# A change to a kernel

A Trainium2 kernel in Tile. Each change is traced through the code before it is run; then its result is given, and at the end why.

## The inputs

The reference program's inputs, by name, type and shape:

~~~text
x: float32 [16, 1024, 32, 32]
L0_conv_w_conv1: float32 [256, 1024]
L0_conv_bn1_s: float32 [256]
L0_conv_bn1_b: float32 [256]
L0_conv_wq: float32 [256, 256]
L0_conv_bnq_s: float32 [256]
L0_conv_bnq_b: float32 [256]
L0_conv_wk: float32 [256, 256]
L0_conv_bnk_s: float32 [256]
L0_conv_bnk_b: float32 [256]
L0_conv_wv: float32 [256, 256]
L0_conv_bnv_s: float32 [256]
L0_conv_bnv_b: float32 [256]
L0_conv_pos_h: float32 [256, 3, 1]
L0_conv_pos_w: float32 [256, 1, 3]
L0_conv_bnatt_s: float32 [256]
L0_conv_bnatt_b: float32 [256]
L0_conv_w_conv3: float32 [1024, 256]
L0_conv_bn3_s: float32 [1024]
L0_conv_bn3_b: float32 [1024]
L1_conv_w1: float32 [256, 1024, 1, 1]
L1_conv_w2: float32 [256, 256, 3, 3]
L1_conv_w3: float32 [1024, 256, 1, 1]
L1_conv_g1: float32 [256]
L1_conv_b1: float32 [256]
L1_conv_m1: float32 [256]
L1_conv_v1: float32 [256]
L1_conv_g2: float32 [256]
L1_conv_b2: float32 [256]
L1_conv_m2: float32 [256]
L1_conv_v2: float32 [256]
L1_conv_g3: float32 [1024]
L1_conv_b3: float32 [1024]
L1_conv_m3: float32 [1024]
L1_conv_v3: float32 [1024]
~~~

## The kernel

This version passes the check below. Parts that the changes do not touch are left out, as marked.

~~~python
from contextlib import ExitStack
import concourse.bass as bass
import concourse.tile as tile
from concourse import mybir
from concourse._compat import with_exitstack
from concourse.ap import AP
F32 = mybir.dt.float32
AF = mybir.ActivationFunctionType
ALU = mybir.AluOpType
AX = mybir.AxisListType
P = 128
B, C, H, W = 16, 1024, 32, 32
HW = H * W
WID = 256
NC = C // P
NW = WID // P
HALF = HW // 2
HROWS = H // 2
KK = 9
HEAD_DIM = 8
EPS = 1e-5
RELU = AF.Relu
CHUNKS = 8
NJ = 4
JROWS = H // NJ
JPIX = JROWS * W
PW = W + 2
HALO = (JROWS + 2) * PW
NPOS = 4
G = P // HEAD_DIM
NH = NW * G
NI = 6
NK = 4
TR = H // 4
TILES = TR * TR
_PARAMS = [
# ... lines 37 to 48 left out
_COL = {}
_NPAR = 0
# ... lines 51 to 53 left out
_NBN = NW + NW + NC
@with_exitstack
def sa_bottleneck_kernel(ctx: ExitStack, tc: tile.TileContext, x, w1t, wqkvt, w3t, u1t, u2t, u3t, params, out):
    nc = tc.nc
    ctx.enter_context(tc.manual_schedule())
    const = ctx.enter_context(tc.tile_pool(name="const", bufs=1))
    wpool = ctx.enter_context(tc.tile_pool(name="wpool", bufs=6))
    xpool = ctx.enter_context(tc.tile_pool(name="xpool", bufs=CHUNKS))
    hpool = ctx.enter_context(tc.tile_pool(name="hpool", bufs=5))
    apool = ctx.enter_context(tc.tile_pool(name="apool", bufs=1))
    ppool = ctx.enter_context(tc.tile_pool(name="ppool", bufs=4))
    zpool = ctx.enter_context(tc.tile_pool(name="zpool", bufs=3))
    psum = ctx.enter_context(tc.tile_pool(name="psum", bufs=4, space=bass.MemoryType.PSUM))
    dram = ctx.enter_context(tc.tile_pool(name="dram", bufs=1, space=bass.MemoryType.DRAM))
    par = const.tile([P, _NPAR], F32, tag="par", name="par")
    nc.scalar.dma_start(par, params)
    uw = dram.tile([NI, 3, P, NW, 2, WID], F32, tag="uw", name="uw")
    ws = dram.tile([2, 2, P, NW, C // 2], F32, tag="ws", name="ws")
    COLUMNS = (1, 3, 2, 4, 0, 5)
    ROWS = ((1, 2), (3, 4), (0, 5))
    queue, pieces, last_use = [], {}, {}
    def source(name, half):
        if name[0] == "U":
            return uw[int(name[1]), half]
        if name in ("w3", "u3"):
            return ws[name == "u3", half]
        if name[1] == "1":
            src = {"w1": w1t, "u1": u1t}[name].rearrange("(c p) n -> p c n", p=P)
            return src[:, half * NC // 2 : (half + 1) * NC // 2]
        at = {"wqk": slice(0, 2 * WID), "wv": slice(2 * WID, 3 * WID)}[name]
        return wqkvt.rearrange("(c p) n -> p c n", p=P)[:, :, at]
    def more_weights():
        if not queue:
            return
        key = name, of, half = queue.pop(0)
        t = wpool.tile([P, HW], F32, tag="w", name=f"{name}{half}_{of[0]}")
        src = source(name, half)
        n, k = src.shape[-1], 1
        for d in src.shape[1:-1]:
            k *= d
        view = t[:, : k * n].rearrange("p (c n) -> p c n", n=n)
        if len(src.shape) == 4:
            view = t.rearrange("p (m j o) -> p m j o", m=NW, j=2)
        if of[1] == 0 and name == "w1":
            for c in range(k):
                nc.sync.dma_start(view[:, c], src[:, c])
        else:
            nc.sync.dma_start(view, src)
        pieces[key] = view
    def done_with(key):
        if last_use[key] == now[0]:
            more_weights()
    now = [0]
    def col(name, j, n=1):
        return par[:, _COL[name] + j : _COL[name] + j + n]
    def bn_block(name):
        return par[:, _COL[name] : _COL[name] + _NBN]
    bn_inv = const.tile([P, _NBN], F32, tag="bn_inv", name="bn_inv")
    bn_sh = const.tile([P, _NBN], F32, tag="bn_sh", name="bn_sh")
    bn_a = const.tile([P, _NBN], F32, tag="bn_a", name="bn_a")
    bn_r = const.tile([P, _NBN], F32, tag="bn_r", name="bn_r")
    bn_t = const.tile([P, _NBN], F32, tag="bn_t", name="bn_t")
# ... lines 116 to 125 left out
    members = const.tile([P, G], F32, tag="members", name="members")
# ... lines 127 to 137 left out
    offsets = const.tile([P, NW, NPOS], F32, tag="offsets", name="offsets")
    pos = const.tile([P, NW, G, NPOS], F32, tag="pos", name="pos")
    for n in range(NW):
        for half, name in enumerate(("L0_conv_pos_h", "L0_conv_pos_w")):
# ... lines 142 to 153 left out
    ones = const.tile([P, P], F32, tag="ones", name="ones")
    nc.gpsimd.memset(ones, 1.0)
    eye = const.tile([P, P], F32, tag="eye", name="eye")
# ... lines 157 to 159 left out
    kp = const.tile([P, NW, H + 2, PW], F32, tag="kp", name="kp")
    nc.gpsimd.memset(kp, 0.0)
    vh = const.tile([P, NW * (H + 2), PW], F32, tag="vh", name="vh")
    scaled = {}
    def load_scaled():
        rooms = vh.rearrange("p r w -> p (r w)"), hpool.tile([P, 2 * HW], F32, tag="h", name="scaled")
        for which, src in enumerate((w3t, u3t)):
            for half in range(2):
                at = rooms[which][:, half * HW :][:, :HW].rearrange("p (n o) -> p n o", n=NW)
                nc.scalar.dma_start(at, src.rearrange("(n p) o -> p n o", p=P)[:, :, halves(half)])
                scaled[which, half] = at
    def clear_hidden():
        nc.gpsimd.memset(vh, 0.0)
    def scale_weights(which):
        scale = (col("L0_conv_bn3_s", 0, NC), bn_inv[:, 2 * NW : 2 * NW + NC])[which]
        row = psum.tile([P, C], F32, tag="ps", name="row")
        diag = ppool.tile([P, 2 * HW], F32, tag="t", name="diag")[:, :C]
        nc.vector.tensor_tensor(
            diag.rearrange("p (o m) -> p o m", m=P),
            eye.unsqueeze(1).to_broadcast([P, NC, P]),
            scale.unsqueeze(2).to_broadcast([P, NC, P]),
            ALU.mult,
        )
        for half in range(2):
            nc.tensor.matmul(row[:, halves(half)], ones, diag[:, halves(half)], start=True, stop=True)
        for half in range(2):
            t = scaled[which, half]
            nc.vector.tensor_tensor(
                t, t, row[:, halves(half)].unsqueeze(1).to_broadcast([P, NW, HALF]), ALU.mult
            )
            nc.sync.dma_start(ws[which, half], t)
    taps = []
    def load_taps():
        n = 3 * WID
        for m, (tag, shape) in enumerate((("e", [P, KK, JPIX]), ("bnv", [P, HEAD_DIM, HALO]))):
            t = apool.tile(shape, F32, tag=tag, name="g").rearrange("p a b -> p (a b)")
            g = [t[:, i * n : (i + 1) * n] for i in range(3)]
            for i in range(3):
                nc.scalar.dma_start(g[i], u2t[m * P : (m + 1) * P, i * n : (i + 1) * n])
            taps.append(g)
    def winograd_weights():
        n = 3 * WID
        one, two, three = (ppool.tile([P, 2 * HW], F32, tag="t", name="g") for _ in range(3))
        def sums(dst, a, s, t0, t1):
            nc.scalar.activation(t0, a[1], AF.Identity, scale=-1 / 6)
            nc.scalar.activation(t1, a[1], AF.Identity, scale=1 / 12)
            nc.vector.tensor_add(s, a[0], a[2])
            for to, op in zip(dst[1:3], (ALU.add, ALU.subtract)):
                nc.vector.scalar_tensor_tensor(to, s, -1 / 6, t0, ALU.mult, op)
            nc.vector.scalar_tensor_tensor(s, a[0], 0.25, a[2], ALU.mult, ALU.add)
            for to, op in zip(dst[3:5], (ALU.add, ALU.subtract)):
                nc.vector.scalar_tensor_tensor(to, s, 1 / 6, t1, ALU.mult, op)
            nc.scalar.activation(dst[0], a[0], AF.Identity, scale=0.25)
            if dst[5] is not None:
                nc.scalar.activation(dst[5], a[2], AF.Identity)
        def along(m, i, row):
            t = hpool.tile([P, 2 * HW], F32, tag="h", name="u")[:, : NI * WID]
            u = t.rearrange("p (j o) -> p j o", j=NI)
            small = three[:, 2 * n :].rearrange("p (j o) -> p j o", o=WID)
            sums(
                [u[:, COLUMNS.index(j)] for j in range(NI)],
                [row[:, j * WID : (j + 1) * WID] for j in range(3)],
                small[:, 0], small[:, 1], one[:, 2 * n : 2 * n + WID],
            )
            nc.sync.dma_start(uw[i, :, :, m].rearrange("k p j o -> p k (j o)"), t.rearrange("p (k n) -> p k n", k=3))
        for m, g in enumerate(taps):
            rows_ = [one[:, :n], one[:, n : 2 * n], two[:, :n], two[:, n : 2 * n], three[:, :n]]
            s = three[:, n : 2 * n]
            t = hpool.tile([P, 2 * HW], F32, tag="h", name="t")
            sums(rows_ + [None], g, s, t[:, :n], t[:, n : 2 * n])
            yield 6.0
            for i, row in enumerate(rows_ + [g[2]]):
                along(m, i, row)
                yield 3.0
    def inside(t, n):
        return t[:, n, 1 : 1 + H, 1 : 1 + W]
    def rows(ap):
        return ap.rearrange("p (r w) -> p r w", w=W)
    def halves(half):
        return slice(half * HALF, (half + 1) * HALF)
    loads, loaded, stored, credits, freed = [], {}, {}, [CHUNKS], []
    def more_loads():
        while credits[0] and loads:
# ... lines 243 to 253 left out
            t = xpool.tile([P, HW], F32, tag="x", name=f"{kind}_{b}_{c}".translate(str.maketrans(" ,", "__", "()")))
            (nc.scalar if kind == "x" and b == 0 else nc.gpsimd).dma_start(t, src)
            loaded[loads.pop(0)] = t
            credits[0] -= 1
    def free(late):
        if late:
            freed.append(1)
            credits[0] += len(freed) - 1
            del freed[1:]
        else:
            credits[0] += 1 + len(freed)
            freed.clear()
        more_loads()
    def piece(name, half):
        return name, owner[now[0], name, half], half
    def reduce_part(c, ps, src, name):
        key = piece(name, c * 2 // NC)
        wt = pieces[key]
        for n in range(NW):
            for half in range(2):
                nc.tensor.matmul(
                    ps[n][:, halves(half)],
                    wt[:, c % (NC // 2), n * P : (n + 1) * P],
                    src[:, halves(half)],
                    start=(c == 0),
                    stop=(c == NC - 1),
                )
        if c % (NC // 2) == NC // 2 - 1:
            done_with(key)
    def two_sums():
        return [psum.tile([P, HW], F32, tag="ps", name="ps") for _ in range(NW)]
    class Expand:
        def __init__(self, name, b, kind, shift):
            self.name, self.b, self.kind, self.shift = name, b, kind, shift
            self.ahead, self.tiles = {}, {}
        def seed(self, o):
            ps = psum.tile([P, HW], F32, tag="ps", name="ps")
            t = self.tiles[o] = loaded.pop((self.kind, self.b, o))
            nc.scalar.activation(ps, t, AF.Identity)
            self.ahead[o] = ps
        def products(self, o):
            key = piece(self.name, o * 2 // NC)
            for half in range(2):
                for n in range(NW):
                    nc.tensor.matmul(
                        self.ahead[o][:, halves(half)],
                        pieces[key][:, n, o % (NC // 2) * P :][:, :P],
                        self.src[:, n, halves(half)],
                        start=False,
                        stop=(n == NW - 1),
                        skip_group_check=True,
                    )
            if o % (NC // 2) == NC // 2 - 1:
                done_with(key)
        def result(self, o, to):
            t = self.tiles.pop(o)
            nc.scalar.activation(t, self.ahead.pop(o), RELU, bias=self.shift(o), scale=1.0)
            nc.scalar.dma_start(to, t)
            return t
    sums = {}
    def expand(name, b):
        if (name, b) not in sums:
            sums[name, b] = (
                Expand(name, b, "s", lambda o: col("L0_conv_bn3_b", o))
                if name == "w3"
                else Expand(name, b, "r", lambda o: bn_sh[:, 2 * NW + o : 2 * NW + o + 1])
            )
        return sums[name, b]
    hidden, projected, attended = {}, {}, {}
    CHUNK, GROUP, RELAY = 3.43, 1.72, 13.0
    def by_quarter(name, b, width, per):
        t = dram.tile([NJ, NW, P * per // HEAD_DIM, width], F32, tag=f"{name}{b}", name=name)
        return t.rearrange("j n c w -> n c j w"), t.rearrange("j n (g d) w -> (j n g) (d w)", d=per)
    def project(b):
        h = hidden.pop(b)
        def conv(which, n):
            ps = psum.tile([P, HW], F32, tag="ps", name="ps")
            name, at = ("wqk", which * WID) if which < 2 else ("wv", 0)
            key, at = piece(name, 0), at + n * P
            for half in range(2):
                for m in range(NW):
                    nc.tensor.matmul(
                        ps[:, halves(half)],
                        pieces[key][:, m, at : at + P],
                        h[:, m, halves(half)],
                        start=(m == 0),
                        stop=(m == NW - 1),
                    )
            if n == NW - 1 and which:
                done_with(key)
            return ps
        def norm(dst, src, name, n, func):
            nc.scalar.activation(
                dst, src, func,
                bias=col(f"L0_conv_{name}_b", n), scale=col(f"L0_conv_{name}_s", n),
            )
        def halo(name, which, func):
            room, backs[name] = by_quarter(name, b, HALO, HEAD_DIM)
            for n in range(NW):
                norm(inside(kp, n), rows(conv(which, n)), name, n, func)
                block = kp[:, n]
                nc.sync.dma_start(
                    room[n], AP(block.tensor, block.offset, [block.ap[0], [JROWS * PW, NJ], [1, HALO]])
                )
                yield CHUNK
        backs = relaid[b] = {}
        q = ppool.tile([P, NW, HW], F32, tag="t", name=f"q_{b}")
        room, backs["q"] = by_quarter("q", b, JPIX, HEAD_DIM)
        for n in range(NW):
            norm(q[:, n, :], conv(0, n), "bnq", n, RELU)
            nc.sync.dma_start(room[n], q[:, n, :].rearrange("p (j w) -> p j w", j=NJ))
            yield CHUNK
        def positions():
            ps = psum.tile([P, HW], F32, tag="ps", name="ps")
            for half in range(2):
                for n in range(NW):
                    nc.tensor.matmul(
                        ps[n * G * NPOS : (n + 1) * G * NPOS, halves(half)],
                        pos[:, n].rearrange("p g t -> p (g t)"),
                        q[:, n, halves(half)],
                        start=True,
                        stop=True,
                    )
            by_offset = q[:, 0, :]
# ... lines 378 to 382 left out
        for n, cost in enumerate(halo("bnk", 1, RELU)):
# ... lines 384 to 392 left out
        for n, cost in enumerate(halo("bnv", 2, AF.Identity)):
# ... lines 394 to 397 left out
    relaid, written, room_for, come = {}, set(), {("qk", 0), ("v", 0)}, {}
    def relay(what, b):
        if not ((what, b) in written and (what, b) in room_for):
            return
        come[what, b] = max(side.vector, side.tensor) if b else side.tensor
        moved, backs = projected.setdefault(b, {}), relaid[b]
        if what == "qk":
            shapes = (("q", "qc", [HEAD_DIM, JPIX]), ("bnk", "bnk", [HEAD_DIM, HALO]), ("pos", "pc", [NPOS, JPIX]))
        else:
            shapes = (("bnv", "bnv", [HEAD_DIM, HALO]),)
        for name, tag, shape in shapes:
            t = apool.tile([P] + shape, F32, tag=tag, name=f"{tag}_{b}")
            nc.gpsimd.dma_start(t.rearrange("p d w -> p (d w)"), backs[name])
            moved[name] = t.rearrange("p d (r w) -> p d r w", w=PW) if shape[1] == HALO else t
    def make_room(what, b):
        room_for.add((what, b))
        relay(what, b)
    def by_row(t):
        return t.rearrange("p d (r w) -> p d r w", w=W)
    def logits(b):
        qc, kc = (projected[b][name] for name in ("q", "bnk"))
        e = apool.tile([P, KK, JPIX], F32, tag="e", name=f"e_{b}")
        for k in range(KK):
            i, j = divmod(k, 3)
            t = ppool.tile([P, HEAD_DIM, JPIX], F32, tag="t", name="prod")
            nc.vector.tensor_tensor(
                by_row(t), by_row(qc), kc[:, :, i : i + JROWS, j : j + W], ALU.mult
            )
            yield 2.3
            nc.vector.tensor_add(t[:, 0:4], t[:, 0:4], t[:, 4:8])
            nc.vector.tensor_add(t[:, 0:2], t[:, 0:2], t[:, 2:4])
            nc.vector.tensor_add(e[:, k, :], t[:, 0], t[:, 1])
            yield 2.4
        pc = projected[b]["pos"]
        by_tap = e.rearrange("p (i j) n -> p i j n", i=3)
        shape = [P, 2, 3, JPIX]
        part = by_tap[:, 0:2]
        nc.vector.tensor_tensor(part, part, pc[:, 0:2].unsqueeze(2).to_broadcast(shape), ALU.add)
        shape = [P, 3, 2, JPIX]
        part = by_tap[:, :, 0:2]
        nc.vector.tensor_tensor(part, part, pc[:, 2:4].unsqueeze(1).to_broadcast(shape), ALU.add)
        yield 3.5
        def tree(op, dst):
            t = ppool.tile([P, 2 * HW], F32, tag="t", name="tree")[:, :HW]
            t = t.rearrange("p (k n) -> p k n", k=4)
            nc.vector.tensor_tensor(t, e[:, 0:4, :], e[:, 4:8, :], op)
            nc.vector.tensor_tensor(t[:, 0:2, :], t[:, 0:2, :], t[:, 2:4, :], op)
            nc.vector.tensor_tensor(dst, t[:, 0, :], t[:, 1, :], op)
            nc.vector.tensor_tensor(dst, dst, e[:, 8, :], op)
        mx = apool.tile([P, JPIX], F32, tag="mx", name="mx")
        tree(ALU.max, mx)
        yield 2.7
        nc.vector.tensor_tensor(e, e, mx.unsqueeze(1).to_broadcast([P, KK, JPIX]), ALU.subtract)
        yield 2.6
        yield None
        nc.scalar.activation(e, e, AF.Exp)
        yield 3.0
        make_room("qk", b + 1)
        se = apool.tile([P, JPIX], F32, tag="mx", name="se")
        tree(ALU.add, se)
        nc.vector.reciprocal(se, se)
        yield 3.9
        weights_of[b] = e, se
    weights_of = {}
    def weighted(b):
        e, se = weights_of.pop(b)
        vc = projected.pop(b)["bnv"]
        acc = ppool.tile([P, HEAD_DIM, JPIX], F32, tag="t", name="acc")
        def term(k, dst):
            i, j = divmod(k, 3)
            nc.vector.tensor_tensor(
                by_row(dst),
                rows(e[:, k, :]).unsqueeze(1).to_broadcast([P, HEAD_DIM, JROWS, W]),
                vc[:, :, i : i + JROWS, j : j + W],
                ALU.mult,
            )
        term(0, acc)
        yield 2.3
        for k in range(1, KK):
            t = ppool.tile([P, HEAD_DIM, JPIX], F32, tag="t", name="term")
            term(k, t)
            nc.vector.tensor_add(acc, acc, t)
            yield 4.6
        nc.vector.tensor_mul(acc, acc, se.unsqueeze(1).to_broadcast([P, HEAD_DIM, JPIX]))
        summed[b], back = by_quarter("a", b, JPIX, HEAD_DIM)
        nc.sync.dma_start(back, acc.rearrange("p d w -> p (d w)"))
        make_room("v", b + 1)
        side.ready[b] = side.vector + 2.3 + RELAY
        fetch_attended()
        yield 2.3
    summed, next_fused = {}, [0]
    def fetch_attended():
        b = next_fused[0]
        if b in summed and b not in attended and b not in relu_done:
            a = attended[b] = hpool.tile([P, NW, HW], F32, tag="h", name=f"a_{b}")
            for n in range(NW):
                nc.sync.dma_start(a[:, n, :].rearrange("p (j w) -> p j w", j=NJ), summed[b][n])
            side.ready[b] = max(side.ready[b], side.tensor + 8.0)
    def finish_attended(b):
        if b in relu_done:
            return
        relu_done.add(b)
        for n in range(NW):
            nc.scalar.activation(
                attended[b][:, n, :], attended[b][:, n, :], RELU,
                bias=col("L0_conv_bnatt_b", n), scale=col("L0_conv_bnatt_s", n),
            )
    relu_done = set()
    def attend(b):
        yield from logits(b)
        yield "v"
        yield from weighted(b)
    forms, form_rooms = {}, {}
    def form_room(b):
        b -= b % NK
        if b not in form_rooms:
            t = dram.tile([NI, 3, P, NK, TILES * NW * 2], F32, tag=f"v{b}", name="v")
            form_rooms[b] = {(i, two): t[i, two] for i in range(NI) for two in range(3)}
        return form_rooms[b]
    def transform(b):
        lines = NW * (H + 2)
        def scaled_sum(to, a, by, b):
            nc.vector.scalar_tensor_tensor(to, a, by, b, ALU.mult, ALU.add)
        def first_two(to, d):
            scaled_sum(to[0], d[2], -4.0, d[4])
            scaled_sum(to[1], d[1], -4.0, d[3])
            nc.vector.tensor_tensor(to[0], to[0], to[1], ALU.add)
            scaled_sum(to[1], to[1], -2.0, to[0])
        def next_two(to, d):
            nc.vector.tensor_tensor(to[0], d[4], d[2], ALU.subtract)
            nc.vector.tensor_tensor(to[1], d[3], d[1], ALU.subtract)
            scaled_sum(to[0], to[1], 2.0, to[0])
            scaled_sum(to[1], to[1], -4.0, to[0])
        def outer_two(to, d):
            for i in range(2):
                scaled_sum(to[i], d[i + 2], -5.0, d[i + 4])
                scaled_sum(to[i], d[i], 4.0, to[i])
        pairs = ((first_two, (1, 2)), (next_two, (3, 4)), (outer_two, (0, 5)))
        t = [ppool.tile([P, 3, TR, lines], F32, tag="t", name="form") for _ in range(2)]
        cols = [AP(vh.tensor, vh.offset + j, [vh.ap[0], [PW, lines], [4, TR]]) for j in range(NI)]
        for make, two in pairs:
            at = [COLUMNS.index(j) for j in two]
            make([t[a // 3][:, a % 3].rearrange("p c l -> p l c") for a in at], cols)
            yield 2.9
        room = form_room(b)
        lines = [u.rearrange("p j c (m r) -> p (j c m) r", m=NW) for u in t]
        for make, two in pairs:
            v = [zpool.tile([P, HW], F32, tag="z", name="v")[:, : 3 * TILES * NW * 2] for _ in two]
            for half in range(2):
                n = 3 * TILES * NW
                make(
                    [u[:, half * n :][:, :n].rearrange("p (l r) -> p l r", r=TR) for u in v],
                    [lines[half][:, :, i : i + 4 * TR - 3 : 4] for i in range(NI)],
                )
            for i, u in zip(two, v):
                u = u.rearrange("p (k n) -> p k n", k=3)
                whole = form_rooms[b - b % NK][i, 0]
                nc.sync.dma_start(
                    AP(
                        whole.tensor, whole[:, b % NK].offset,
                        [[NK * TILES * NW * 2, P], [P * NK * TILES * NW * 2, 3], [1, TILES * NW * 2]],
                    ),
                    u,
                )
            yield 4.5
        forms[b - b % NK] = forms.get(b - b % NK, 0) + 1
        more_loads()
    def winograd_conv(b):
        ys = [hpool.tile([P, NW, HW], F32, tag="h", name=f"y_{b + k}") for k in range(NK)]
        for k in range(NK):
            hidden_one[b + k] = ys[k]
        place = [
            [y.rearrange("p n (r four w) -> p four (n r) w", four=4, w=W)[:, r] for r in range(4)] for y in ys
        ]
        acc, ones, twos, z = {}, {}, {}, {}
        def products(i, two):
            if i not in acc:
                acc[i] = psum.tile([P, 2, NK, NW, TILES], F32, tag="ps", name="ps")
            key = piece(f"U{i}", two)
            v = loaded.pop(("V", b, (i, two))).rearrange("p (k j c m r) -> p j m k r c", k=NK, j=2, c=TR, m=NW)
            for at in range(2):
                start = two == 0 or (two == 2 and at == 1)
                for n in range(NW):
                    for m in range(NW):
                        nc.tensor.matmul(
                            acc[i][:, at, :, n, :],
                            pieces[key][:, m, at, n * P : (n + 1) * P],
                            v[:, at, m],
                            start=(start and m == 0 and n == 0),
                            stop=(m == NW - 1),
                            skip_group_check=True,
                        )
            done_with(key)
            free(False)
        def pair(t):
            return t.rearrange("p (a n) -> p a n", a=2)
        def bank(i, at):
            return acc[i][:, at].rearrange("p k n t -> p (k n t)")
        def copied(i, of, by):
            t = of[i] = zpool.tile([P, HW], F32, tag="z", name="z")
            nc.scalar.activation(t, acc[i].rearrange("p a k n t -> p (a k n t)"), AF.Identity, scale=by)
        def scaled_sum(to, a, by, b):
            nc.vector.scalar_tensor_tensor(to, a, by, b, ALU.mult, ALU.add)
        def along(i):
            nc.vector.tensor_tensor(ones[i], ones[i], twos[i], ALU.subtract)
            t = z[i] = ppool.tile([P, 2 * HW], F32, tag="t", name="z")
            to = t.rearrange("p (n c) -> p c n", c=4)
            d, s = pair(ones[i]), pair(twos[i])
            scaled_sum(to[:, 1], d[:, 1], 2.0, d[:, 0])
            scaled_sum(to[:, 3], d[:, 1], 8.0, d[:, 0])
            scaled_sum(to[:, 2], s[:, 1], 4.0, s[:, 0])
            return 3.4
        def last(i):
            to = z[i].rearrange("p (n c) -> p c n", c=4)
            nc.vector.tensor_tensor(to[:, 0], pair(twos[i])[:, 1], bank(i, 0), ALU.add)
            nc.vector.tensor_tensor(to[:, 3], to[:, 3], bank(i, 1), ALU.add)
            def of_image(i, k):
                return z[i][:, k * NW * HW // 4 :][:, : NW * HW // 4].rearrange("p (l w) -> p l w", w=W)
            if i in (1, 3):
                return 1.4
            if i == 2:
                for k in range(NK):
                    nc.vector.tensor_tensor(place[k][0], of_image(1, k), of_image(2, k), ALU.add)
                    nc.vector.tensor_tensor(place[k][1], of_image(1, k), of_image(2, k), ALU.subtract)
                return 7.0
# ... lines 623 to 634 left out
        for one, two in ROWS:
            for part in range(3):
                for i in (one, two):
# ... lines 638 to 640 left out
                    elif part == 1:
                        copied(i, twos, 1.0)
                        side.other(along(i))
                    else:
                        side.other(last(i))
                    yield CHUNK
    hidden_one = {}
    def finish_winograd(b):
        y = hidden_one[b]
        for n in range(NW):
            nc.scalar.activation(
                y[:, n, :], y[:, n, :], RELU,
                bias=bn_sh[:, NW + n : NW + n + 1], scale=bn_inv[:, NW + n : NW + n + 1],
            )
    class Side:
        def __init__(self):
            self.tensor = self.vector = 20.0
            self.jobs, self.ready = [], {}
        def add(self, b):
            self.jobs.append({"b": b, "parts": attend(b), "needs": "qk", "waits": False})
        def first(self, b, parts, at):
            place = sum("at" in job for job in self.jobs)
            self.jobs.insert(place, {"b": b, "parts": parts, "at": at})
        def begins(self):
            job = self.jobs[0]
            if "at" in job:
                return max(self.vector, job["at"])
            what = job["needs"], job["b"]
            return max(self.vector + 0.5 * job["waits"], come[what] + RELAY if what in come else 1e6)
        def step(self):
            job = self.jobs[0]
            waits = job.get("waits")
            self.vector = self.begins() - (0.5 if waits else 0.0)
            if waits:
                self.tensor = max(self.tensor, self.vector + 0.5)
                self.vector = self.tensor
                job["waits"] = False
            cost = next(job["parts"], "end")
            if cost == "end":
                self.jobs.remove(job)
            elif cost == "v":
                job["needs"] = cost
            elif cost is None:
                job["waits"] = job["b"] > 0
            else:
                self.vector += cost
        def run(self):
            while self.jobs and self.begins() < self.tensor:
                self.step()
        def passes(self, us, leave=True):
            self.tensor += us
            if leave:
                self.run()
        def other(self, us):
            self.vector = max(self.vector, self.tensor) + us
        def finish(self, b):
            while any(job["b"] == b for job in self.jobs):
                self.step()
        def until(self, us):
            self.tensor = max(self.tensor, us)
            self.run()
    side = Side()
    stages = []
    for text in (
# ... lines 705 to 708 left out
    ):
        for word in text.split():
            b, _, of = word[1:].partition(":")
            for letter in "CQV" if word[0] == "P" else word[0]:
                kind = {"C": "conv1", "Q": "qk", "V": "v", "F": "fused", "W": "wino", "U": "u3"}[letter]
                stages.append((kind, int(b), [int(o) for o in of] or range(NC)))
    def weights_of_stage(kind, b, of):
        if kind == "conv1":
            return [("w1", half) for half in range(2)]
# ... lines 718 to 729 left out
    for at, (kind, b, of) in enumerate(stages):
        for name, half in weights_of_stage(kind, b, of):
# ... lines 732 to 747 left out
    def first_conv(b):
        ps = two_sums()
        for c in range(NC):
            reduce_part(c, ps, loaded.pop(("x", b, c)), "w1")
            free(False)
            if c == NC - 1:
                h = hidden[b] = hpool.tile([P, NW, HW], F32, tag="h", name=f"h_{b}")
                for n in range(NW):
                    nc.scalar.activation(
                        h[:, n, :], ps[n], RELU, bias=col("L0_conv_bn1_b", n), scale=col("L0_conv_bn1_s", n)
                    )
            yield CHUNK
    def hidden_rows(n):
        return vh[:, n * (H + 2) + 1 :][:, :H, 1 : 1 + W]
    def fused(b, then):
# ... lines 763 to 768 left out
        following = [(conv3, o) for o in range(2, NC)] + then
        done, ps = {}, None
        for o in range(NC + 1):
            if o < NC:
                conv3.products(o)
                room = stored[b, o] = dram.tile([P, HW], F32, tag=f"r{b}_{o}", name="r")
                done[o] = conv3.result(o, room)
                if o < len(following):
                    into, which = following[o]
                    into.seed(which)
                yield CHUNK
            if o:
                ps = ps or two_sums()
                reduce_part(o - 1, ps, done.pop(o - 1), "u1")
                free(True)
                if o == NC:
                    for n in range(NW):
                        nc.scalar.activation(
                            hidden_rows(n), rows(ps[n]), RELU,
                            bias=bn_sh[:, n : n + 1], scale=bn_inv[:, n : n + 1],
                        )
                    side.first(None, transform(b), side.tensor + CHUNK + 2.5)
                yield CHUNK
    def last_sum(b, of, then):
        last = expand("u3", b)
        last.src = hidden_one[b]
        following = [(last, o) for o in of[2:]] + then
        for at, o in enumerate(of):
            last.products(o)
            if at < len(following):
                into, which = following[at]
                into.seed(which)
            last.result(o, out[b, o * P : (o + 1) * P, :])
            free(True)
            yield CHUNK
    def seeds(at):
        if at < len(stages):
            kind, b, of = stages[at]
            if kind in ("fused", "u3"):
                return [(expand("w3" if kind == "fused" else "u3", b), o) for o in of[:2]]
        return []
    hooks = {}
    def run(at):
        now[0] = at
        kind, b, of = stages[at]
        then = seeds(at + 1)
        for after in stages[at : at + 3]:
            if after[0] == "fused":
                next_fused[0] = after[1]
                break
        fetch_attended()
        if kind == "fused":
            parts, count = fused(b, then), 2 * NC
        elif kind == "u3":
            parts, count = last_sum(b, of, then), len(of)
        elif kind == "conv1":
            parts, count = first_conv(b), NC
        elif kind == "qk":
            parts, count = projections.setdefault(b, project(b)), 5
        elif kind == "v":
            parts, count = projections[b], 2
        else:
            while any("at" in job for job in side.jobs):
                side.step()
            parts, count = winograd_conv(b), 18
        alone = kind not in ("fused", "u3")
        for part in range(count):
            if alone and then and part >= count - 2 and kind != "wino":
                into, which = then[part - count + 2]
                if which not in into.ahead and which not in into.tiles:
                    into.seed(which)
            if made:
                finish_winograd(made.pop(0))
            cost = next(parts)
            if part == 0 and kind == "fused" and stages[at + 1][0] == "fused":
                next_fused[0] = stages[at + 1][1]
            fetch_attended()
            side.passes(cost, leave=kind != "wino")
            if kind != "wino":
                for c in list(attended):
                    if side.ready[c] + 8 < side.tensor:
                        finish_attended(c)
            if (kind, b, part) in hooks:
                hooks[kind, b, part]()
        if kind == "wino":
            following = then or seeds(at + 2)
            following[0][0].seed(following[0][1])
            finish_winograd(b)
            made.extend(range(b + 1, b + NK))
            if then:
                following[1][0].seed(following[1][1])
                finish_winograd(made.pop(0))
    made = []
    def at_first():
        more_loads()
        load_taps()
        load_scaled()
        for _ in range(4):
            more_weights()
        side.first(None, winograd_weights(), 24.0)
        hooks["v", 0, 0] = lambda: scale_weights(0)
        hooks["v", 0, 1] = lambda: scale_weights(1)
        hooks["conv1", 2, 0] = clear_hidden
    at_first()
    for at in range(len(stages)):
        run(at)
def kernel(**inputs):
# ... lines 876 to 881 left out
    def columns(v):
        v = v.reshape(-1, P, v.size // v.shape[0])
        return v.transpose(1, 0, 2).reshape(P, -1)
# ... lines 885 to 896 left out
    for name, v in layout.items():
        v = _np.ascontiguousarray(v)
        arrays[f"in_{name}_dram"] = v
        args.append(
            nc.dram_tensor(f"in_{name}_dram", v.shape, _mybir.dt.from_np(v.dtype), kind="ExternalInput").ap()
        )
    args.append(nc.dram_tensor("out_0_dram", (B, C, HW), _mybir.dt.float32, kind="ExternalOutput").ap())
# ... lines 904 to 908 left out
~~~

## The check

Each version is built for the chip and then run in the instruction-level simulator with its race detector on. The run must end, and the outputs must be finite and agree with the reference within bounds. A version can fail by a data race, a semaphore race, a deadlock, NaN or inf, wrong values, a read of memory that it has not written, or a refusal by the build. The simulator fills memory that was never written with NaN and refuses most reads of bytes that still belong to an earlier tile. Tile gives a tile its slot at its first write; tiles of one tag take their slots in the order in which the code first writes them, while other ready work may be reordered; a deadlock over slots is found when the kernel is built.

## Change 1, to the kernel above

~~~diff
--- before.py
+++ after.py
@@ -61,7 +61,7 @@
     xpool = ctx.enter_context(tc.tile_pool(name="xpool", bufs=CHUNKS))
     hpool = ctx.enter_context(tc.tile_pool(name="hpool", bufs=5))
     apool = ctx.enter_context(tc.tile_pool(name="apool", bufs=1))
-    ppool = ctx.enter_context(tc.tile_pool(name="ppool", bufs=4))
+    ppool = ctx.enter_context(tc.tile_pool(name="ppool", bufs=2))
     zpool = ctx.enter_context(tc.tile_pool(name="zpool", bufs=3))
     psum = ctx.enter_context(tc.tile_pool(name="psum", bufs=4, space=bass.MemoryType.PSUM))
     dram = ctx.enter_context(tc.tile_pool(name="dram", bufs=1, space=bass.MemoryType.DRAM))
@@ -173,7 +173,7 @@
     def scale_weights(which):
         scale = (col("L0_conv_bn3_s", 0, NC), bn_inv[:, 2 * NW : 2 * NW + NC])[which]
         row = psum.tile([P, C], F32, tag="ps", name="row")
-        diag = ppool.tile([P, 2 * HW], F32, tag="t", name="diag")[:, :C]
+        diag = zpool.tile([P, HW], F32, tag="z", name="diag")
         nc.vector.tensor_tensor(
             diag.rearrange("p (o m) -> p o m", m=P),
             eye.unsqueeze(1).to_broadcast([P, NC, P]),
@@ -199,7 +199,8 @@
             taps.append(g)
     def winograd_weights():
         n = 3 * WID
-        one, two, three = (ppool.tile([P, 2 * HW], F32, tag="t", name="g") for _ in range(3))
+        first, second = (ppool.tile([P, 4 * HW], F32, tag="t", name="g") for _ in range(2))
+        one, two, three = first[:, : 2 * HW], first[:, 2 * HW :], second[:, : 2 * HW]
         def sums(dst, a, s, t0, t1):
             nc.scalar.activation(t0, a[1], AF.Identity, scale=-1 / 6)
             nc.scalar.activation(t1, a[1], AF.Identity, scale=1 / 12)
@@ -224,8 +225,7 @@
             nc.sync.dma_start(uw[i, :, :, m].rearrange("k p j o -> p k (j o)"), t.rearrange("p (k n) -> p k n", k=3))
         for m, g in enumerate(taps):
             rows_ = [one[:, :n], one[:, n : 2 * n], two[:, :n], two[:, n : 2 * n], three[:, :n]]
-            s = three[:, n : 2 * n]
-            t = hpool.tile([P, 2 * HW], F32, tag="h", name="t")
+            s, t = three[:, n : 2 * n], second[:, 2 * HW :]
             sums(rows_ + [None], g, s, t[:, :n], t[:, n : 2 * n])
             yield 6.0
             for i, row in enumerate(rows_ + [g[2]]):
@@ -320,7 +320,7 @@
             )
         return sums[name, b]
     hidden, projected, attended = {}, {}, {}
-    CHUNK, GROUP, RELAY = 3.43, 1.72, 13.0
+    CHUNK, RELAY, EXP, LATE = 3.43, 13.0, 3.0, 30.0
     def by_quarter(name, b, width, per):
         t = dram.tile([NJ, NW, P * per // HEAD_DIM, width], F32, tag=f"{name}{b}", name=name)
         return t.rearrange("j n c w -> n c j w"), t.rearrange("j n (g d) w -> (j n g) (d w)", d=per)
@@ -357,7 +357,7 @@
                 )
                 yield CHUNK
         backs = relaid[b] = {}
-        q = ppool.tile([P, NW, HW], F32, tag="t", name=f"q_{b}")
+        q = hpool.tile([P, NW, HW], F32, tag="h", name=f"q_{b}")
         room, backs["q"] = by_quarter("q", b, JPIX, HEAD_DIM)
         for n in range(NW):
             norm(q[:, n, :], conv(0, n), "bnq", n, RELU)
@@ -417,17 +417,20 @@
     def logits(b):
         qc, kc = (projected[b][name] for name in ("q", "bnk"))
         e = apool.tile([P, KK, JPIX], F32, tag="e", name=f"e_{b}")
-        for k in range(KK):
-            i, j = divmod(k, 3)
-            t = ppool.tile([P, HEAD_DIM, JPIX], F32, tag="t", name="prod")
-            nc.vector.tensor_tensor(
-                by_row(t), by_row(qc), kc[:, :, i : i + JROWS, j : j + W], ALU.mult
-            )
-            yield 2.3
-            nc.vector.tensor_add(t[:, 0:4], t[:, 0:4], t[:, 4:8])
-            nc.vector.tensor_add(t[:, 0:2], t[:, 0:2], t[:, 2:4])
-            nc.vector.tensor_add(e[:, k, :], t[:, 0], t[:, 1])
-            yield 2.4
+        t = ppool.tile([P, 2, HEAD_DIM, JPIX], F32, tag="t", name="prod")
+        for k in range(0, KK, 2):
+            of = min(2, KK - k)
+            for two in range(of):
+                i, j = divmod(k + two, 3)
+                nc.vector.tensor_tensor(
+                    by_row(t[:, two]), by_row(qc), kc[:, :, i : i + JROWS, j : j + W], ALU.mult
+                )
+            yield 2.3 * of
+            u = t[:, :of]
+            nc.vector.tensor_add(u[:, :, 0:4], u[:, :, 0:4], u[:, :, 4:8])
+            nc.vector.tensor_add(u[:, :, 0:2], u[:, :, 0:2], u[:, :, 2:4])
+            nc.vector.tensor_add(e[:, k : k + of, :], u[:, :, 0], u[:, :, 1])
+            yield 2.3 * of
         pc = projected[b]["pos"]
         by_tap = e.rearrange("p (i j) n -> p i j n", i=3)
         shape = [P, 2, 3, JPIX]
@@ -437,24 +440,19 @@
         part = by_tap[:, :, 0:2]
         nc.vector.tensor_tensor(part, part, pc[:, 2:4].unsqueeze(1).to_broadcast(shape), ALU.add)
         yield 3.5
-        def tree(op, dst):
-            t = ppool.tile([P, 2 * HW], F32, tag="t", name="tree")[:, :HW]
-            t = t.rearrange("p (k n) -> p k n", k=4)
-            nc.vector.tensor_tensor(t, e[:, 0:4, :], e[:, 4:8, :], op)
-            nc.vector.tensor_tensor(t[:, 0:2, :], t[:, 0:2, :], t[:, 2:4, :], op)
-            nc.vector.tensor_tensor(dst, t[:, 0, :], t[:, 1, :], op)
-            nc.vector.tensor_tensor(dst, dst, e[:, 8, :], op)
         mx = apool.tile([P, JPIX], F32, tag="mx", name="mx")
-        tree(ALU.max, mx)
+        nc.vector.tensor_reduce(mx, e.rearrange("p k n -> p n k"), AX.X, ALU.max)
         yield 2.7
         nc.vector.tensor_tensor(e, e, mx.unsqueeze(1).to_broadcast([P, KK, JPIX]), ALU.subtract)
         yield 2.6
-        yield None
-        nc.scalar.activation(e, e, AF.Exp)
-        yield 3.0
+        yield lambda: nc.scalar.activation(e, e, AF.Exp)
         make_room("qk", b + 1)
         se = apool.tile([P, JPIX], F32, tag="mx", name="se")
-        tree(ALU.add, se)
+        t = zpool.tile([P, 4, JPIX], F32, tag="z", name="tree")
+        nc.vector.tensor_add(t, e[:, 0:4, :], e[:, 4:8, :])
+        nc.vector.tensor_add(t[:, 0:2, :], t[:, 0:2, :], t[:, 2:4, :])
+        nc.vector.tensor_add(se, t[:, 0, :], t[:, 1, :])
+        nc.vector.tensor_add(se, se, e[:, 8, :])
         nc.vector.reciprocal(se, se)
         yield 3.9
         weights_of[b] = e, se
@@ -462,7 +460,8 @@
     def weighted(b):
         e, se = weights_of.pop(b)
         vc = projected.pop(b)["bnv"]
-        acc = ppool.tile([P, HEAD_DIM, JPIX], F32, tag="t", name="acc")
+        both = ppool.tile([P, 2, HEAD_DIM, JPIX], F32, tag="t", name="acc")
+        acc, t = both[:, 0], both[:, 1]
         def term(k, dst):
             i, j = divmod(k, 3)
             nc.vector.tensor_tensor(
@@ -474,7 +473,6 @@
         term(0, acc)
         yield 2.3
         for k in range(1, KK):
-            t = ppool.tile([P, HEAD_DIM, JPIX], F32, tag="t", name="term")
             term(k, t)
             nc.vector.tensor_add(acc, acc, t)
             yield 4.6
@@ -533,22 +531,21 @@
                 scaled_sum(to[i], d[i + 2], -5.0, d[i + 4])
                 scaled_sum(to[i], d[i], 4.0, to[i])
         pairs = ((first_two, (1, 2)), (next_two, (3, 4)), (outer_two, (0, 5)))
-        t = [ppool.tile([P, 3, TR, lines], F32, tag="t", name="form") for _ in range(2)]
+        t = ppool.tile([P, 4 * HW], F32, tag="t", name="form")[:, : NI * TR * lines]
+        t = t.rearrange("p (j c l) -> p j c l", j=NI, c=TR)
         cols = [AP(vh.tensor, vh.offset + j, [vh.ap[0], [PW, lines], [4, TR]]) for j in range(NI)]
         for make, two in pairs:
             at = [COLUMNS.index(j) for j in two]
-            make([t[a // 3][:, a % 3].rearrange("p c l -> p l c") for a in at], cols)
+            make([t[:, a].rearrange("p c l -> p l c") for a in at], cols)
             yield 2.9
         room = form_room(b)
-        lines = [u.rearrange("p j c (m r) -> p (j c m) r", m=NW) for u in t]
+        t = t.rearrange("p j c (m r) -> p (j c m) r", m=NW)
         for make, two in pairs:
-            v = [zpool.tile([P, HW], F32, tag="z", name="v")[:, : 3 * TILES * NW * 2] for _ in two]
-            for half in range(2):
-                n = 3 * TILES * NW
-                make(
-                    [u[:, half * n :][:, :n].rearrange("p (l r) -> p l r", r=TR) for u in v],
-                    [lines[half][:, :, i : i + 4 * TR - 3 : 4] for i in range(NI)],
-                )
+            v = [zpool.tile([P, HW], F32, tag="z", name="v")[:, : NI * TILES * NW] for _ in two]
+            make(
+                [u.rearrange("p (l r) -> p l r", r=TR) for u in v],
+                [t[:, :, i : i + 4 * TR - 3 : 4] for i in range(NI)],
+            )
             for i, u in zip(two, v):
                 u = u.rearrange("p (k n) -> p k n", k=3)
                 whole = form_rooms[b - b % NK][i, 0]
@@ -569,7 +566,7 @@
         place = [
             [y.rearrange("p n (r four w) -> p four (n r) w", four=4, w=W)[:, r] for r in range(4)] for y in ys
         ]
-        acc, ones, twos, z = {}, {}, {}, {}
+        acc, ones, twos, z, rooms = {}, {}, {}, {}, []
         def products(i, two):
             if i not in acc:
                 acc[i] = psum.tile([P, 2, NK, NW, TILES], F32, tag="ps", name="ps")
@@ -600,8 +597,10 @@
             nc.vector.scalar_tensor_tensor(to, a, by, b, ALU.mult, ALU.add)
         def along(i):
             nc.vector.tensor_tensor(ones[i], ones[i], twos[i], ALU.subtract)
-            t = z[i] = ppool.tile([P, 2 * HW], F32, tag="t", name="z")
-            to = t.rearrange("p (n c) -> p c n", c=4)
+            if i % 2 == (i > 0):
+                rooms.append(ppool.tile([P, 4 * HW], F32, tag="t", name="z"))
+            z[i] = rooms[-1][:, (i % 2 == (i == 0)) * 2 * HW :][:, : 2 * HW]
+            to = z[i].rearrange("p (n c) -> p c n", c=4)
             d, s = pair(ones[i]), pair(twos[i])
             scaled_sum(to[:, 1], d[:, 1], 2.0, d[:, 0])
             scaled_sum(to[:, 3], d[:, 1], 8.0, d[:, 0])
@@ -655,37 +654,53 @@
     class Side:
         def __init__(self):
             self.tensor = self.vector = 20.0
-            self.jobs, self.ready = [], {}
+            self.jobs, self.firsts, self.exp, self.ready = [], [], None, {}
         def add(self, b):
-            self.jobs.append({"b": b, "parts": attend(b), "needs": "qk", "waits": False})
-        def first(self, b, parts, at):
-            place = sum("at" in job for job in self.jobs)
-            self.jobs.insert(place, {"b": b, "parts": parts, "at": at})
+            self.jobs.append({"b": b, "parts": attend(b), "needs": "qk", "at": 0.0})
+        def first(self, parts, at, late):
+            self.firsts.append({"parts": parts, "at": at, "late": late})
         def begins(self):
-            job = self.jobs[0]
-            if "at" in job:
-                return max(self.vector, job["at"])
-            what = job["needs"], job["b"]
-            return max(self.vector + 0.5 * job["waits"], come[what] + RELAY if what in come else 1e6)
+            other, at = None, 1e6
+            if self.jobs:
+                other = self.jobs[0]
+                what = other["needs"], other["b"]
+                at = max(self.vector, other["at"], come[what] + RELAY if what in come else 1e6)
+                if self.exp:
+                    at = max(at, self.exp[0] + EXP)
+            if self.firsts:
+                job = self.firsts[0]
+                if job.get("begun") or self.vector > job["late"] or max(self.vector, job["at"]) < at:
+                    return job, max(self.vector, job["at"])
+            return other, at
         def step(self):
-            job = self.jobs[0]
-            waits = job.get("waits")
-            self.vector = self.begins() - (0.5 if waits else 0.0)
-            if waits:
-                self.tensor = max(self.tensor, self.vector + 0.5)
-                self.vector = self.tensor
-                job["waits"] = False
+            job, self.vector = self.begins()
+            if self.exp and ("needs" in job or self.exp[0] < self.tensor):
+                self.fire()
             cost = next(job["parts"], "end")
             if cost == "end":
-                self.jobs.remove(job)
+                (self.jobs if "needs" in job else self.firsts).remove(job)
+            elif "needs" not in job:
+                job["begun"] = True
+                self.vector += cost
             elif cost == "v":
                 job["needs"] = cost
-            elif cost is None:
-                job["waits"] = job["b"] > 0
+            elif callable(cost):
+                self.exp = self.vector, cost
+                if job["b"] == 0:
+                    self.fire()
             else:
                 self.vector += cost
+        def fire(self):
+            at, exp = self.exp
+            exp()
+            self.exp = None
+            self.jobs[0]["at"] = max(at, self.tensor) + EXP
         def run(self):
-            while self.jobs and self.begins() < self.tensor:
+            while True:
+                if self.exp and self.exp[0] < self.tensor:
+                    self.fire()
+                if self.begins()[1] >= self.tensor:
+                    return
                 self.step()
         def passes(self, us, leave=True):
             self.tensor += us
@@ -695,6 +710,12 @@
             self.vector = max(self.vector, self.tensor) + us
         def finish(self, b):
             while any(job["b"] == b for job in self.jobs):
+                if self.exp and not self.firsts:
+                    self.tensor = max(self.tensor, self.exp[0])
+                    self.fire()
+                self.step()
+        def finish_firsts(self):
+            while self.firsts:
                 self.step()
         def until(self, us):
             self.tensor = max(self.tensor, us)
@@ -782,12 +803,13 @@
                 reduce_part(o - 1, ps, done.pop(o - 1), "u1")
                 free(True)
                 if o == NC:
+                    side.finish_firsts()
                     for n in range(NW):
                         nc.scalar.activation(
                             hidden_rows(n), rows(ps[n]), RELU,
                             bias=bn_sh[:, n : n + 1], scale=bn_inv[:, n : n + 1],
                         )
-                    side.first(None, transform(b), side.tensor + CHUNK + 2.5)
+                    side.first(transform(b), side.tensor + CHUNK + 6.0, side.tensor + LATE)
                 yield CHUNK
     def last_sum(b, of, then):
         last = expand("u3", b)
@@ -828,8 +850,7 @@
         elif kind == "v":
             parts, count = projections[b], 2
         else:
-            while any("at" in job for job in side.jobs):
-                side.step()
+            side.finish_firsts()
             parts, count = winograd_conv(b), 18
         alone = kind not in ("fused", "u3")
         for part in range(count):
@@ -865,7 +886,7 @@
         load_scaled()
         for _ in range(4):
             more_weights()
-        side.first(None, winograd_weights(), 24.0)
+        side.first(winograd_weights(), 24.0, 0.0)
         hooks["v", 0, 0] = lambda: scale_weights(0)
         hooks["v", 0, 1] = lambda: scale_weights(1)
         hooks["conv1", 2, 0] = clear_hidden
~~~

### Trace

1. The hunks, in diff order.
   - `ppool` goes from 4 to 2 buffers. Its tag "t" now holds tiles of up to 4*HW floats.
   - `diag` moves to `zpool` tag "z".
   - `winograd_weights` carves `one`, `two`, `three` and its scratch `t` from two 16 KiB tiles.
   - `GROUP` goes; `EXP` and `LATE` come in.
   - `q` moves to `hpool` tag "h" (5 slots).
   - `logits` handles two taps per step in one tile, takes its maximum by `tensor_reduce`, defers the exponential as a lambda, and puts the sum tree in "z".
   - `weighted` keeps `acc` and `t` in one tile.
   - `transform` uses one form tile.
   - `winograd_conv` keeps a list `rooms` of 16 KiB tiles for `z`.
   - `Side` splits into `jobs` and `firsts`, with `fire` and `finish_firsts`; the callers of `first` change.

2. Space. Tag "t" was 4 × 8192 = 32768 bytes per partition and is now 2 × 16384 = 32768. `diag` needs C = 1024 floats, exactly a z tile of HW floats. The pool sizes do not grow.

3. `winograd_weights`. With n = 768, `one` uses 0..1536, then 1536..1792 of 2048. `three[:, 2 * n :]` is 512 wide, so two 256-wide `small` pieces. `t` is `second[:, 2 * HW :]`, of which 0..1536 are used. No piece overlaps another, and each is written by `sums` before it is read. The generator holds both slots until its end. Could `logits(0)` want a slot meanwhile? It is entered with late = 0.0 and `self.vector` starts at 20, so `self.vector > job["late"]` selects it ahead of any job. Order in the code is therefore safe.

4. `logits` shapes. `t` is [128, 2, 8, 256], 16384 bytes. At k = 0, `of` = 2 writes taps 0 and 1. At k = 4, taps 4 and 5. At k = 8, `of` = 1 and only `t[:, 0]` is written; `u = t[:, :1]` reads only that. `e[:, k : k + of, :]` is [128, of, 256], as is `u[:, :, 0]`. The reduction runs along the free axis, which VectorE can do. `tree` is 4 × 256 floats, a full z tile.

5. Is the deferred exponential always issued before `se` is formed? The generator resumes only through `step`, where `"needs" in job` makes `if self.exp and (...)` call `fire()` before `next`. The `Exp` is thus traced before the reads of `e`, and Tile tracks the dependency. `fire` sets `self.jobs[0]["at"]`, and that job is still first because only `step` removes jobs. With no jobs and no firsts, `begins` gives 1e6, at which `run` returns.

6. `transform`. NI*TR*lines = 6*8*68 = 3264 ≤ 4096. Viewed as (6*8*2) = 96 lines of 34, the slices i : i+29 : 4 give 8 values, the last at 5+28 = 33. The outputs are 96*8 = 768 = NI*TILES*NW. `side.finish_firsts()` stands before the writes of `hidden_rows`, so an earlier transform's reads of `vh` are traced first. Clean.

7. `q` in `hpool`. Live tiles of tag "h" can include `h`, `q`, `a` and the `y` tiles, four from each convolution. Whether five slots suffice depends on the stage list and on parts of `project` that are left out. This stays open.

8. `rooms` in `winograd_conv`. Which `i` take a new tile under `if i % 2 == (i > 0)`?
   - i = 1: 1 == True, new, offset 0.
   - i = 2: 0 == True is false, shares; offset test 0 == False is true, so 2*HW.
   - i = 3: new. i = 4: shares.
   - i = 0: 0 == False, new; offset test 0 == True is false, so 0.
   - i = 5: 1 == True, new again; offset test 1 == False is false, so 0.
   
   So the row (0, 5) takes two 16 KiB tiles, not one. No values collide, since each has its own tile.

9. Lifetimes of those tiles. The loop is `for one, two in ROWS: for part in range(3): for i in (one, two)`. In the last row, part 1 calls `along(0)` then `along(5)`, each first-writing a room; `last(0)`, which reads `z[0]`, comes in part 2. Rooms 0 and 5 must therefore be live together, which fills both slots of "t". In the earlier version these two took 2 of 4 slots.

10. Can anything else hold a slot of "t" at that time? Before the convolution only `side.finish_firsts()` runs, which empties `firsts` and leaves unfinished `jobs`. During it `side.passes(cost, leave=kind != "wino")` does not run them. An attention job suspended in the tap loop of `logits` still holds `prod`, now one tile from k = 0 to k = 8; suspended in the loop of `weighted` it holds `both`. Its remaining accesses are written only after the wino stage.

11. With such a job suspended, one slot is left.
    - Room (1,2) takes it. `last(2)` comes before `along(3)`, so (3,4) can follow if the left-out lines do not read `z[1]` later.
    - Room 0 takes it next. Room 5 finds one slot with the job's tile and the other with room 0.
    - Room 0 is released only after `last(0)`, behind `along(5)` on VectorE; the job's tile only after instructions later still. Neither can come first.
    
    That is a cycle over slots, found at build.

12. Is a suspension likely? One attention costs about 41 for the tap products, 13 for softmax and 42 for weighting, near 96 units, against 2*NC*3.43 ≈ 55 for one fused stage. Most yields fall while a tile is held; only the few between the tap loop and `acc` hold none. Convolutions come once per four images, and at those before the last the next image's attention would plausibly be under way. The stage list and the head of `fused` are left out, so the exact point cannot be computed.

13. Weighing. Shapes, initialisation and ordering close in steps 3 to 6. The leading fault is the two-slot demand of rooms 0 and 5 while a suspended job keeps a slot; step 7 adds a lesser risk of the same class. The forecast is a slot deadlock at build. The doubt is whether every convolution happens to start between tile-holding parts.

Verdict before the run: it deadlocks (chance of passing: 27 in 100).

### Result

The version deadlocked.

~~~text
DeadlockException: Deadlock detected!
Tile z_2688 (needed by I-2689, InstTensorScalarPtr from kernel.py::597) is waiting for a slot of tag 't' of pool 'ppool' (bufs=2); all of that tag's slots are held by prod_2258, z_2669.
Tile r_1_0_2775 (needed by I-2776, InstDMACopy from kernel.py::255) is waiting for a slot of tag 'x' of pool 'xpool' (bufs=8); all of that tag's slots are held by r_0_0_2588, r_0_1_2602, r_0_2_2635, r_0_3_2650, r_0_4_2664, r_0_5_2683, r_0_6_2702, r_0_7_2720.
If the tiles on a line above must be live at the same time, raise bufs= for their tag or give some of them another tag.
  line 925, in kernel: with _tile.TileContext(nc) as tc:
~~~

## Trying a fix

Steps 8 to 11 found this fault. `prod_2258` is the suspended attention job's tile, `z_2669` is room 0, and `z_2688`, first written by I-2689 through `scaled_sum`, is room 5; the two slots of tag 't' cannot hold all three. Rooms 0 and 5 must share.

~~~diff
--- before.py
+++ after.py
@@ -598,7 +598,7 @@
         def along(i):
             nc.vector.tensor_tensor(ones[i], ones[i], twos[i], ALU.subtract)
-            if i % 2 == (i > 0):
+            if i in (0, 1, 3):
                 rooms.append(ppool.tile([P, 4 * HW], F32, tag="t", name="z"))
-            z[i] = rooms[-1][:, (i % 2 == (i == 0)) * 2 * HW :][:, : 2 * HW]
+            z[i] = rooms[-1][:, (i in (2, 4, 5)) * 2 * HW :][:, : 2 * HW]
             to = z[i].rearrange("p (n c) -> p c n", c=4)
             d, s = pair(ones[i]), pair(twos[i])
~~~

Each row now takes one 16 KiB tile, its images at offsets 0 and 2 * HW, so the convolution needs one slot beside the suspended job's tile. The three rooms follow one another as each row's last sums finish, provided the left-out lines read no earlier row's `z`. Space is unchanged. The remaining risk is the five slots of tag "h", which now also hold `q` and which this deadlock could have hidden; passing is more likely than not. Chance of passing: 77 in 100.

The patched version passed the check.

The run confirms that one room per row clears the deadlock; it tests no hunk alone, and the patched version was not run on a chip. The patch cures the fault for the check, giving up separate release of `z[0]` and `z[5]`. "its images" should read the row's two `i`. The forecast for the patch rested on left-out lines, which may read an earlier row's `z`, and on the left-out stage list.

## Why change 1 failed

A tile waits at its first write for a slot. If each holder's last use is written later on the same in-order engine, neither can come first; `tc.manual_schedule()` likely keeps VectorE's work in code order. Before the change four slots protected these lines: two `z` tiles of a row, one tile of a suspended job, and one spare. With two slots, each row may take one.

On a chip. The build stops while the instructions are being ordered, so no program exists and nothing reaches a chip.

The trace in hindsight. The forecast was right, by the real cause. Steps 8 to 11 decided it. The message settles step 12's guess about where a job stands; that guess and step 7 rested on left-out lines.

Step 12 is false in "only the few between the tap loop and `acc` hold none": the closing `yield 2.3` of `weighted`, after the last access to `acc`, holds none either. Between the tap products and `acc` there are seven, counting the tap loop's own last one. The costs recount as 41.4, 12.7 without the exponential, and 41.4, together 95.5.

Step 7's doubt closes: the patched version keeps `q` in `hpool` and passed.

To carry over. When tiles are merged into fewer, larger ones and `bufs` falls, evaluate the sharing test for every index in loop order, and count the tiles live together, including one held by a job suspended across that stage.
